# Completion semaphores for the q_table window loads that SP and Activation share in the message pass

A Trainium2 kernel in raw Bass, reviewed for correctness before it was run.

## The reference

~~~python
import numpy as np
import jax
import jax.numpy as jnp
def _softmax(x, axis=-1):
    return jax.nn.softmax(x, axis=axis)
def _gelu(x):
    return jax.nn.gelu(x, approximate=True)
def _silu(x):
    return jax.nn.silu(x)
def _sigmoid(x):
    return jax.nn.sigmoid(x)
def _layernorm(x, axis=-1, eps=1e-05):
    m = jnp.mean(x, axis=axis, keepdims=True)
    v = jnp.var(x, axis=axis, keepdims=True)
    return (x - m) / jnp.sqrt(v + eps)
def _scatter_add(tgt, idx, src, axis=0):
    return tgt.at[idx].add(src)
def _segment_sum(src, seg, n):
    return jax.ops.segment_sum(src, seg, n)
kernel_name = 'mk_gnn_preln_d1_gnn_r8_4cb004'
def setup_inputs(seed: int=0):
    np.random.seed(seed)
    _w = jnp.asarray
    def _rec_inputs():
        import jax
        import jax.numpy as jnp
        _gk = jax.random.key(seed)
        x = -0.0001006 + 1 * jax.random.normal(jax.random.fold_in(_gk, 1), (6250, 96), jnp.float32)
        src = jax.random.randint(jax.random.fold_in(_gk, 2), (100000,), 0, 6250, jnp.int32)
        dst = jnp.minimum((6250 * jax.random.uniform(jax.random.fold_in(_gk, 3), (100000,)) ** 2.0).astype(jnp.int32), 49999)
        _o = jnp.argsort(dst, stable=True)
        src = src[_o]
        dst = dst[_o]
        edge_attr_4 = 0.000714719 + 1.00021 * jax.random.normal(jax.random.fold_in(_gk, 11), (100000, 4), jnp.float32)
        return (x, src, dst, edge_attr_4)
    x, src, dst, edge_attr_4 = _rec_inputs()
    def _L0_gnn_setup():
        import jax, jax.numpy as jnp
        import numpy as np
        EPS = 1e-05
        def _mlp(h, W, b, gamma, beta):
            h = jax.nn.relu(h @ W + b)
            mu = jnp.mean(h, axis=0)
            var = jnp.mean(jnp.square(h - mu), axis=0)
            return gamma * (h - mu) * jax.lax.rsqrt(var + EPS) + beta
        key = jax.random.key(seed)
        ks = jax.random.split(key, 10)
        N, E, C_in, C_out, E_dim = (6250, 100000, 96, 96, 4)
        x = jax.random.normal(ks[0], (N, C_in), dtype=jnp.float32)
        edge_index = jax.random.randint(ks[1], (2, E), 0, N, dtype=jnp.int64)
        edge_attr = jax.random.normal(ks[2], (E, E_dim), dtype=jnp.float32)
        s = lambda fan_in: 1.0 / np.sqrt(fan_in)
        W_node = jax.random.uniform(ks[3], (C_in, C_out), jnp.float32, -s(C_in), s(C_in))
        b_node = jnp.zeros((C_out,), jnp.float32)
        g_node = jnp.ones((C_out,), jnp.float32)
        beta_node = jnp.zeros((C_out,), jnp.float32)
        W_edge = jax.random.uniform(ks[4], (E_dim, C_out), jnp.float32, -s(E_dim), s(E_dim))
        b_edge = jnp.zeros((C_out,), jnp.float32)
        g_edge = jnp.ones((C_out,), jnp.float32)
        beta_edge = jnp.zeros((C_out,), jnp.float32)
        M_in = 2 * C_in + C_out
        W_msg = jax.random.uniform(ks[5], (M_in, C_out), jnp.float32, -s(M_in), s(M_in))
        b_msg = jnp.zeros((C_out,), jnp.float32)
        g_msg = jnp.ones((C_out,), jnp.float32)
        beta_msg = jnp.zeros((C_out,), jnp.float32)
        return dict(x=x, edge_index=edge_index, edge_attr=edge_attr, W_node=W_node, b_node=b_node, g_node=g_node, beta_node=beta_node, W_edge=W_edge, b_edge=b_edge, g_edge=g_edge, beta_edge=beta_edge, W_msg=W_msg, b_msg=b_msg, g_msg=g_msg, beta_msg=beta_msg)
    _L0_gnn_all = _L0_gnn_setup()
    _L0_gnn_in = {k: v for k, v in _L0_gnn_all.items() if k in ('W_node', 'b_node', 'g_node', 'beta_node', 'W_edge', 'b_edge', 'g_edge', 'beta_edge', 'W_msg', 'b_msg', 'g_msg', 'beta_msg')}
    del _L0_gnn_all
    return {'x': x, 'src': src, 'dst': dst, 'edge_attr_4': edge_attr_4, 'L0_gnn_W_node': _L0_gnn_in['W_node'], 'L0_gnn_b_node': _L0_gnn_in['b_node'], 'L0_gnn_g_node': _L0_gnn_in['g_node'], 'L0_gnn_beta_node': _L0_gnn_in['beta_node'], 'L0_gnn_W_edge': _L0_gnn_in['W_edge'], 'L0_gnn_b_edge': _L0_gnn_in['b_edge'], 'L0_gnn_g_edge': _L0_gnn_in['g_edge'], 'L0_gnn_beta_edge': _L0_gnn_in['beta_edge'], 'L0_gnn_W_msg': _L0_gnn_in['W_msg'], 'L0_gnn_b_msg': _L0_gnn_in['b_msg'], 'L0_gnn_g_msg': _L0_gnn_in['g_msg'], 'L0_gnn_beta_msg': _L0_gnn_in['beta_msg']}
def reference(x, src, dst, edge_attr_4, L0_gnn_W_node, L0_gnn_b_node, L0_gnn_g_node, L0_gnn_beta_node, L0_gnn_W_edge, L0_gnn_b_edge, L0_gnn_g_edge, L0_gnn_beta_edge, L0_gnn_W_msg, L0_gnn_b_msg, L0_gnn_g_msg, L0_gnn_beta_msg):
    import jax
    import jax.numpy as jnp
    def _L0_gnn_ref(x, edge_index, edge_attr, W_node, b_node, g_node, beta_node, W_edge, b_edge, g_edge, beta_edge, W_msg, b_msg, g_msg, beta_msg):
        import jax, jax.numpy as jnp
        import numpy as np
        EPS = 1e-05
        def _mlp(h, W, b, gamma, beta):
            h = jax.nn.relu(h @ W + b)
            mu = jnp.mean(h, axis=0)
            var = jnp.mean(jnp.square(h - mu), axis=0)
            return gamma * (h - mu) * jax.lax.rsqrt(var + EPS) + beta
        node_feat = _mlp(x, W_node, b_node, g_node, beta_node)
        edge_feat = _mlp(edge_attr, W_edge, b_edge, g_edge, beta_edge)
        row, col = (edge_index[0], edge_index[1])
        message = jnp.concatenate([x[row], x[col], edge_feat], axis=1)
        message = _mlp(message, W_msg, b_msg, g_msg, beta_msg)
        agg = jax.ops.segment_sum(message, col, num_segments=node_feat.shape[0])
        return agg + node_feat
    edge_index = jnp.stack([src, dst])
    h = jnp.maximum(_layernorm(x, axis=-1), 0.0)
    x = x + _L0_gnn_ref(h, edge_index, edge_attr_4, L0_gnn_W_node, L0_gnn_b_node, L0_gnn_g_node, L0_gnn_beta_node, L0_gnn_W_edge, L0_gnn_b_edge, L0_gnn_g_edge, L0_gnn_beta_edge, L0_gnn_W_msg, L0_gnn_b_msg, L0_gnn_g_msg, L0_gnn_beta_msg)
    return x
_drawn_inputs = setup_inputs
def setup_inputs(seed=0):
    import zlib
    import numpy as np
    out = dict(_drawn_inputs(seed))
    spreads = {'L0_gnn_b_node': (0.0, 0.576),
     'L0_gnn_g_node': (1.0, 0.6),
     'L0_gnn_beta_node': (0.0, 0.8),
     'L0_gnn_b_edge': (0.0, 0.1),
     'L0_gnn_g_edge': (1.0, 0.2),
     'L0_gnn_beta_edge': (0.0, 0.286),
     'L0_gnn_b_msg': (0.0, 0.1),
     'L0_gnn_g_msg': (1.0, 0.2),
     'L0_gnn_beta_msg': (0.0, 0.1)}
    factors = {}
    for name, (base, spread) in spreads.items():
        noise = np.random.default_rng([zlib.crc32(name.encode()), seed]).standard_normal(out[name].shape)
        drawn = base * np.exp(spread * noise) if base else spread * noise
        out[name] = jnp.asarray(drawn.astype(out[name].dtype))
    for name, factor in factors.items():
        out[name] = (out[name] * factor).astype(out[name].dtype)
    return out
~~~

## The kernel before

This version failed with a semaphore race:

~~~text
SemaphoreRace: PE (I-8859) waits for semaphore $169 q_in3 >= 3104, which can be met by SP (I-4352) (incremented it to 3088), SP (I-4357) (incremented it to 3104) and also by Activation (I-7988) (incremented it to 3120), Activation (I-7993) (incremented it to 3136): on hardware the wait may pass after either.
~~~

Parts that the change does not touch are left out, as marked.

~~~python
import concourse.bass as bass
from concourse import mybir
from contextlib import ExitStack
N, E, C, EF = 6250, 100000, 96, 4
P = 128
TILE = P
TPG = 4
GROUP = TPG * TILE
NG = -(-E // GROUP)
NTILES = NG * TPG
LAST_EDGES = E - (NG - 1) * GROUP
LAST_TILES = -(-LAST_EDGES // TILE)
LAST_ROWS = LAST_EDGES - (LAST_TILES - 1) * TILE
EP = NG * GROUP
WIN = 96
NB = -(-(N + WIN) // P)
NP = NB * P
NQ = -(-NB // 4)
EPS = 1e-5
STACK = (("hi", "hi"), ("hi", "mid"), ("hi", "lo"), ("mid", "hi"), ("mid", "mid"), ("lo", "hi"))
EROWS = EF + 1
KROWS = len(STACK) * EROWS
TWIN = 30
REL_T, REL_G = KROWS, KROWS + 3
KX = KROWS + 6
ROWS, ROW_F = EP // 1024, 1024
ROW_LAST = E - (ROWS - 1) * ROW_F
SPLIT_F = EROWS * EP // P
BODY = 4
LOOPS = NG // BODY
RAW = 12
RING = 60
AHEAD = 3
IDX_W = NTILES
LN_CHUNK = 10
RAW_CHUNK = 2
NODE_CHUNK = -(-N // LOOPS)
GEN_WINS = -(-N // WIN)
M1 = C + 1
RAMP_AT = P
WN_AT = RAMP_AT + WIN
BM_AT = WN_AT + 4 * C
VEC_AT = BM_AT + C
HOT_AT = VEC_AT + 7
PACKED = HOT_AT + TWIN + WIN
P1_LOOPS = NG // 8
P1_TAIL = NG % 8 // 2
Q_LOOPS = 3
RAW_LOOPS = 3
P1_PEELED = Q_LOOPS + RAW_LOOPS
MLP_CHUNK = N // (P1_LOOPS + 1)
HW = WIN + C + 1
W_GATHER, W_SCALES, W_DIAG = (8, 4), 9, 2
def graph_layer(nc, x_rows, x_nodes, x_t, src_cols, dst_cols, dst_rows, row_bases, tile_bases, edge_rows, packed, w_edge,
                out_t):
    fp32, bf16, i32 = mybir.dt.float32, mybir.dt.bfloat16, mybir.dt.int32
    ALU, ACT, AX = mybir.AluOpType, mybir.ActivationFunctionType, mybir.AxisListType.X
    p_table = nc.dram_tensor("p_table", (NP, C), fp32, kind="Internal").ap()
    q_table = nc.dram_tensor("q_table", (NP, C), fp32, kind="Internal").ap()
    x_stack = nc.dram_tensor("x_stack", (KX, EP), bf16, kind="Internal").ap()
    with ExitStack() as ctx:
        def sb(name, shape, dt=fp32):
            return ctx.enter_context(nc.sbuf_tensor(name, shape, dt))
        def sem(name):
            return ctx.enter_context(nc.semaphore(name))
# ... lines 66 to 93 left out
        edge_st = sb("edge_st", [C, NG, 6])
        node_st = sb("node_st", [C, P1_LOOPS + 1, 6])
        ln_buf = sb("ln_buf", [P, 2, 6 * (NB + RAW * TPG)])
        ln_st = ln_buf[:, 0, :].rearrange("p (b s) -> p b s", s=6)
        ln_w = ln_buf[:, 1, :].rearrange("p (s b) -> p s b", s=6)
        ident_b = sb("ident_b", [P, P], bf16)
        ones = sb("ones", [P, 1])
        pk = sb("pk", [P, PACKED])
        ident, ramp = pk[:, 0:P], pk[:, RAMP_AT:RAMP_AT + WIN]
        wn, w1, w2 = (pk[:, WN_AT + k * C:WN_AT + (k + 1) * C] for k in range(3))
        w3 = pk[0:C, WN_AT + 3 * C:WN_AT + 4 * C]
        bm_row, vec = pk[0:M1, BM_AT:BM_AT + C], pk[0:C, VEC_AT:VEC_AT + 7]
        we5 = sb("we5", [EROWS, M1])
        we_split = sb("we_split", [EROWS, 3, M1], bf16)
        we_stack = sb("we_stack", [P, P], bf16)
        hot_coef = sb("hot_coef", [P, WIN], bf16)
        sc = sb("sc", [C, 16])
        t_col = sb("t_col", [C, M1])
        fold = sb("fold", [C, M1])
        diag = sb("diag", [C, C])
        s_diag = sb("s_diag", [M1, C])
        bad = sb("bad", [P, 8])
        flag = sb("flag", [1, 1], i32)
        ln_rstd, ln_mean, ln_shift = ln_w[:, 3, :], ln_w[:, 4, :], ln_w[:, 5, :]
        pa = ctx.enter_context(nc.psum_tensor("pa", [P, 2, 512], fp32))
        pb = ctx.enter_context(nc.psum_tensor("pb", [P, 2, 512], fp32))
        pc = ctx.enter_context(nc.psum_tensor("pc", [P, 2, 512], fp32))
        pd = ctx.enter_context(nc.psum_tensor("pd", [P, 2, 512], fp32))
        B_NODE, G_NODE, BT_NODE, G_EDGE, BT_EDGE, G_MSG, BT_MSG = range(7)
        x_in = [sem(f"x_in{c}") for c in range(NB // LN_CHUNK)]
        edge_in = sem("edge_in")
        consts_in = sem("consts_in")
        we_in = sem("we_in")
        dst_in = sem("dst_in")
        src_first = sem("src_first")
        src_in = sem("src_in")
        zeroed = sem("zeroed")
        h_zeroed = sem("h_zeroed")
        rel_ready = sem("rel_ready")
        rel_stored = sem("rel_stored")
        dve_step = sem("dve_step")
        ln_var = sem("ln_var")
        ln_sqrt = sem("ln_sqrt")
        z_ready = sem("z_ready")
        z_turned = sem("z_turned")
        z_scales = sem("z_scales")
        z_by_act = sem("z_by_act")
        h_kept = sem("h_kept")
        p_made = sem("p_made")
        p_kept = sem("p_kept")
        p_stored = sem("p_stored")
        q_made = sem("q_made")
        q_kept = sem("q_kept")
        q_stored = sem("q_stored")
        node_made = sem("node_made")
        node_relu = sem("node_relu")
        node_stat = sem("node_stat")
        split_step = sem("split_step")
        raw_done = [sem(f"raw_done{k}") for k in range(RAW // RAW_CHUNK)]
        agg_zeroed = sem("agg_zeroed")
        stack_stored = sem("stack_stored")
        we_ready = sem("we_ready")
        we_placed = sem("we_placed")
        bad_ready = sem("bad_ready")
        bad_counted = sem("bad_counted")
        flag_ready = sem("flag_ready")
        res_in = sem("res_in")
        sqrt_asked = sem("sqrt_asked")
        sqrt_done = sem("sqrt_done")
        shift_ready = sem("shift_ready")
        shift_made = sem("shift_made")
        p1_x = [sem(f"p1_x{k}") for k in range(4)]
        p1_lin = sem("p1_lin")
        p1_relu = sem("p1_relu")
        p1_stat = sem("p1_stat")
        main_ready = sem("main_ready")
        gather_done = [sem(f"gather_done{k}") for k in range(4)]
        gathered = sem("gathered")
        x_main = [sem(f"x_main{k}") for k in range(2)]
        q_in = [sem(f"q_in{k}") for k in range(4)]
        edge_lin = sem("edge_lin")
        edge_relu = sem("edge_relu")
        hot_lin = sem("hot_lin")
        hot_built = sem("hot_built")
        pre_summed = sem("pre_summed")
        pre_added = sem("pre_added")
        msg_relu = sem("msg_relu")
        win_summed = sem("win_summed")
        win_added = sem("win_added")
        gram_added = sem("gram_added")
        node_added = sem("node_added")
        gen_turn = sem("gen_turn")
        gen_x = sem("gen_x")
        gen_rows = sem("gen_rows")
        gen_claimed = sem("gen_claimed")
        gen_lin = sem("gen_lin")
        gen_relu = sem("gen_relu")
        gen_sum = sem("gen_sum")
        gen_dst = sem("gen_dst")
        gen_pre = sem("gen_pre")
        gen_msg = sem("gen_msg")
        gen_gram = sem("gen_gram")
        gen_hot = sem("gen_hot")
        gen_win = sem("gen_win")
        gen_step = sem("gen_step")
        messages_done = sem("messages_done")
        fold_ready = sem("fold_ready")
        fold_turned = sem("fold_turned")
        diag_kept = sem("diag_kept")
        out_made = sem("out_made")
        out_ready = sem("out_ready")
        out_stored = sem("out_stored")
        N_LN = NB // LN_CHUNK
        N_RAW = RAW // RAW_CHUNK
        N_RAW_EARLY = N_RAW - Q_LOOPS
        def at(i, j):
            return i + j // BODY, j % BODY
        def num(i, j):
            return i * BODY + j
        def exists(i, j):
            return not isinstance(i, int) or 0 <= num(i, j) < NG
        def wait(eng, s, value):
            if not isinstance(value, int) or value > 0:
                eng.wait_ge(s, value)
        def tiles(i, j):
            return LAST_TILES if isinstance(i, int) and num(i, j) == NG - 1 else TPG
        def passes(eng, body):
            body(0)
            with eng.Fori(1, LOOPS - 1) as i:
                body(i)
            body(LOOPS - 1)
        assert MLP_CHUNK * (P1_LOOPS + 1) == N and NQ <= 4 * Q_LOOPS + 1
        assert RAW == 4 * RAW_LOOPS and N_RAW == N_RAW_EARLY + Q_LOOPS
        def p1_passes(eng, body, tail):
            for i in range(P1_PEELED):
                body(i)
            with eng.Fori(P1_PEELED, P1_LOOPS) as i:
                body(i)
            tail(P1_LOOPS)
        def p1_quads(i, k):
            if not isinstance(i, int) or i >= Q_LOOPS:
                return []
            u = 4 * i + k
            return [q for q in (u, u + 1) if q < NQ and (q == u or u == 4 * Q_LOOPS - 1)]
        def p1_raw_turn(i, k):
            return [NQ + 4 * (i - Q_LOOPS) + k] if isinstance(i, int) and Q_LOOPS <= i < P1_PEELED else []
        def p1_raw_table(i, k):
            return [q for t in p1_raw_turn(i, k) for q in (t - 1, t) if q >= NQ and (q < t or t == NQ + RAW - 1)]
        def p1_raw_ln(i):
            return [N_LN + N_RAW_EARLY + i] if isinstance(i, int) and i < Q_LOOPS else []
        def node_cols(i):
            return min(NODE_CHUNK, N - i * NODE_CHUNK) if isinstance(i, int) else NODE_CHUNK
        def quad(q):
            return min(4, NB - 4 * q) if q < NQ else TPG
        def rows_of(q):
            return zn[:, 4 * q:4 * q + quad(q), :] if q < NQ else raw[:, (q - NQ) * TPG:(q - NQ + 1) * TPG, :]
        def h_of(q):
            return h_t[:, 512 * q:512 * q + 128 * quad(q)] if q < NQ else hot_n[:, q % 2, :]
        def turned(q):
            return pb[0:C, q % 2, 0:128 * quad(q)] if q < NQ else pd[0:C, 1, :]
        def ln_blocks(c):
# ... lines 255 to 270 left out
        def _(sp):
# ... lines 272 to 296 left out
            def load_p1(i, units=4):
                for k in range(units):
                    u = i * 4 + k
                    wait(sp, p1_lin, u - 3)
                    sp.dma_start(xs[0:KROWS, k, :], x_stack[0:KROWS, bass.ts(u, 2 * GROUP)]).then_inc(p1_x[k], 16)
                if isinstance(i, int) and 0 < i <= Q_LOOPS:
                    for q in [q for j in range(4) for q in p1_quads(i - 1, j)]:
                        sp.wait_ge(q_kept, q + 1)
                        sp.dma_start(q_table[512 * q:512 * q + 128 * quad(q), :].rearrange("(b p) c -> p b c", p=P),
                                     rows_of(q)).then_inc(q_stored, 16)
            for i in range(P1_PEELED + 1):
# ... lines 308 to 317 left out
            def load_res(i):
                wait(sp, node_added, i)
                n = node_cols(i)
                sp.dma_start(res[:, 0:n], x_t[:, bass.ds(i * NODE_CHUNK, n)]).then_inc(res_in, 16)
            sp.wait_ge(p1_lin, NG // 2)
            sp.wait_ge(q_stored, 16 * NQ)
# ... lines 324 to 327 left out
            with sp.If(outside < 1):
                for g in range(NG):
                    i, j = at(0, g)
                    if g % 2 == 0:
                        wait(sp, hot_lin, g - 2)
                        sp.dma_start(xs[0:KX, j // 2, :], x_stack[:, g * GROUP:(g + 2) * GROUP]).then_inc(
                            x_main[j // 2], 16)
                        _, at_node = nc.values_load_multi_w_load_instructions(
                            bases[0:1, NG + g * TPG:NG + (g + 2) * TPG], [mybir.EngineType.SP], min_val=0,
                            max_val=N - 1,
                            skip_runtime_bounds_check_because="a node of an edge, below N by the kind of input")
                    wait(sp, pre_summed, g - 3)
                    for t in range(2):
                        sp.dma_start(w3q[M1:M1 + TWIN, j, t, :],
                                     q_table[bass.ds(at_node[g % 2 * TPG + t], TWIN), :]).then_inc(q_in[j], 16)
                    if j == BODY - 1:
                        load_res(i)
            with sp.Else():
                with sp.Fori(0, NG) as g:
                    sp.wait_ge(gen_turn, g + 1)
                    sp.dma_start(xs[0:KX, 0, 0:GROUP], x_stack[:, bass.ds(g * GROUP, GROUP)]).then_inc(gen_x, 16)
                    sp.dma_start(gen_i[:, :], dst_cols[:, bass.ds(g * TPG, TPG)]).then_inc(gen_dst, 16)
                    sp.dma_start(src_idx[:, 0:TPG], src_cols[:, bass.ds(g * TPG, TPG)]).then_inc(gen_dst, 16)
                passes(sp, load_res)
            for q in range(NQ):
# ... lines 353 to 357 left out
        def _(pool):
# ... lines 359 to 362 left out
            def row_gather(tile, table, idx, done):
                nc.gpsimd.indirect_dma_start(
                    out=ring[:, tile * C:(tile + 1) * C], out_offset=None, in_=table,
                    in_offset=bass.IndirectOffsetOnAxis(ap=idx, axis=0)).then_inc(done, 16)
            pool.wait_ge(src_first, 16)
            for g in range(RAW):
# ... lines 369 to 387 left out
            with pool.Else():
                pool.wait_ge(q_stored, 16 * NQ)
                pool.wait_ge(p_kept, NQ + RAW)
                with pool.Fori(0, NG) as g:
# ... lines 392 to 394 left out
                    for t in range(TPG):
                        row_gather(t, p_table, src_idx[:, t:t + 1], gen_rows)
                        row_gather(TPG + t, q_table, gen_i[:, t:t + 1], gen_rows)
        @block.scalar
        def _(act):
# ... lines 400 to 431 left out
                                                bias=ln_shift[:, b0 + b:b0 + b + 1],
                                                scale=ln_rstd[:, b0 + b:b0 + b + 1])
                last.then_inc(z_by_act, 1)
                if c + 1 < N_LN:
                    ln_root(c + 1)
                if c > 0:
                    keep_quads(c - 1)
                if c == N_LN - 2:
                    split(0)
                if c == N_LN - 1:
                    keep_quads(c)
            split(1)
            split(2)
            for c in range(N_LN, N_LN + N_RAW_EARLY):
                ln_root(c)
            act.wait_ge(we_ready, 1)
            for k, (_, part) in enumerate(STACK):
                act.dma_start(we_stack[k * EROWS:(k + 1) * EROWS, 0:M1],
                              we_split[:, ("hi", "mid", "lo").index(part), :]).then_inc(we_placed, 16)
            act.wait_ge(p_stored, 16 * NQ)
            act.wait_ge(split_step, 5)
            def p1_unit(i, k):
                u = i * 4 + k
                act.wait_ge(p1_lin, u + 1)
                wait(act, p1_stat, u - 1)
                nc.scalar.activation(r_sb[0:C, k % 2, :], (pa, pb)[k % 2][0:C, :, :].rearrange("c a b -> c (a b)"),
                                     ACT.Relu).then_inc(p1_relu, 1)
                if k == 1:
                    for c in p1_raw_ln(i):
                        ln_root(c)
                for q in p1_raw_turn(i, k):
                    keep_h(q)
                for q in p1_raw_table(i, k):
                    keep_p(q)
                for q in p1_quads(i, k):
                    act.wait_ge(q_made, q + 1)
                    nc.scalar.copy(rows_of(q).rearrange("p b c -> p (b c)"),
                                   pc[:, q % 2, 0:C * quad(q)]).then_inc(q_kept, 1)
            def p1_body(i, units=4):
                for k in range(units):
                    p1_unit(i, k)
                act.wait_ge(node_made, i + 1)
                nc.scalar.activation(node_t[:, bass.ds(i * MLP_CHUNK, MLP_CHUNK)], pd[0:C, 0, 0:MLP_CHUNK], ACT.Relu,
                                     bias=vec[:, B_NODE:B_NODE + 1]).then_inc(node_relu, 1)
            p1_passes(act, p1_body, lambda i: p1_body(i, P1_TAIL))
            act.wait_ge(sqrt_asked, 1)
            nc.scalar.sqrt(sc[:, 4:6], sc[:, 2:4]).then_inc(sqrt_done, 1)
            act.wait_ge(flag_ready, 1)
            outside = act.value_load(flag[0:1, 0:1], min_val=0, max_val=2 * P)
            act.wait_ge(main_ready, 1)
            with act.If(outside < 1):
                def keep_edges(i, j):
                    i, j = at(i, j)
                    if not exists(i, j):
                        return
                    g, n = num(i, j), tiles(i, j) * TILE
                    act.wait_ge(edge_lin, g + 1)
                    wait(act, pre_summed, g - 1)
                    nc.scalar.activation(r_sb[:, j % 2, 0:n], pa[:, j % 2, 0:n], ACT.Relu).then_inc(edge_relu, 1)
                def keep_messages(i, j):
                    i, j = at(i, j)
                    if not exists(i, j):
                        return
                    g, n = num(i, j), tiles(i, j)
                    wait(act, win_summed, g - 3)
                    act.wait_ge(pre_added, g + 1)
                    nc.scalar.activation(hm[:, j, 0:n, WIN:WIN + C],
                                         pc[:, j % 2, 0:n * C].rearrange("p (t c) -> p t c", c=C),
                                         ACT.Relu).then_inc(msg_relu, 1)
                def load_q(i, j):
                    i, j = at(i, j)
                    if not exists(i, j):
                        return
                    g = num(i, j)
                    wait(act, pre_summed, g - 3)
                    _, at_node = nc.values_load_multi_w_load_instructions(
                        bases[0:1, bass.ds(g * TPG + NG + 2, 2)], [mybir.EngineType.Activation], min_val=0, max_val=N - 1,
                        skip_runtime_bounds_check_because="a node of an edge, below N by the kind of input")
                    for t in range(2, tiles(i, j)):
                        act.dma_start(w3q[M1:M1 + TWIN, j, t, :],
                                      q_table[bass.ds(at_node[t - 2], TWIN), :]).then_inc(q_in[j], 16)
                act.wait_ge(q_stored, 16 * NQ)
                for g in range(BODY):
                    load_q(0, g)
                keep_edges(0, 0)
                keep_edges(0, 1)
                keep_messages(0, 0)
                def fast(i):
                    for j in range(BODY):
                        keep_edges(i, j + 2)
                        keep_messages(i, j + 1)
                        load_q(i, j + BODY)
                passes(act, fast)
            with act.Else():
                with act.Fori(0, NG) as g:
                    act.wait_ge(gen_lin, g + 1)
                    nc.scalar.activation(r_sb[0:M1, 0, 0:GROUP], pa[0:M1, 0, :], ACT.Relu).then_inc(gen_relu, 1)
                    act.wait_ge(gen_pre, g + 1)
                    nc.scalar.activation(hm[:, 0, :, WIN:WIN + C],
                                         pc[:, 0, 0:TPG * C].rearrange("p (t c) -> p t c", c=C),
                                         ACT.Relu).then_inc(gen_msg, 1)
            act.wait_ge(sqrt_asked, 2)
            nc.scalar.sqrt(sc[:, 12:13], sc[:, 11:12]).then_inc(sqrt_done, 1)
        @block.tensor
        def _(pe):
            pe.wait_ge(consts_in, 16)
            def turn(q):
                chunk = max(c for c in range(N_LN + N_RAW) if q in ln_quads(c))
                pe.wait_ge(z_ready, chunk + 1)
                if ln_by_act(chunk):
                    pe.wait_ge(z_by_act, chunk + 1)
                wait(pe, h_kept, q - 1 if q < NQ else q)
                for b in range(quad(q)):
                    last = nc.tensor.transpose(turned(q)[:, 128 * b:128 * b + 128], rows_of(q)[:, b, :], ident[:, :])
                last.then_inc(z_turned, 1)
            def table(q, w, made):
                for b in range(quad(q)):
                    last = nc.tensor.matmul(pc[:, q % 2, C * b:C * b + C], h_of(q)[:, 128 * b:128 * b + 128], w[:, :],
                                            start=True, stop=True)
                last.then_inc(made, 1)
            turn(0)
            pe.wait_ge(h_zeroed, 16)
            for q in range(NQ):
                if q + 1 < NQ:
                    turn(q + 1)
                pe.wait_ge(h_kept, q + 1)
                wait(pe, p_kept, q - 1)
                table(q, w1, p_made)
                if q == NQ - 1:
                    pe.wait_ge(bad_ready, 1)
                    nc.tensor.matmul(pd[0:1, 0, 0:4], ones[:, :], bad[:, 4:8], start=True,
                                     stop=True).then_inc(bad_counted, 1)
            pe.wait_ge(p_kept, NQ)
            pe.wait_ge(we_placed, 16 * len(STACK))
            def p1_unit(i, k):
                u = i * 4 + k
                pe.wait_ge(p1_x[k], i * 16 + 16)
                wait(pe, p1_relu, u - 1)
                for half in range(2):
                    last = nc.tensor.matmul((pa, pb)[k % 2][0:M1, half, :], we_stack[:, 0:M1],
                                            xs[:, k, half * GROUP:(half + 1) * GROUP], start=True, stop=True)
                last.then_inc(p1_lin, 1)
                for q in p1_raw_turn(i, k):
                    turn(q)
                for q in p1_raw_table(i, k):
                    pe.wait_ge(h_kept, q + 1)
                    pe.wait_ge(p_kept, q - 1)
                    pe.wait_ge(q_kept, NQ)
                    table(q, w1, p_made)
                for q in p1_quads(i, k):
                    wait(pe, q_kept, q - 1)
                    table(q, w2, q_made)
            def p1_body(i, units=4):
                for k in range(units):
                    p1_unit(i, k)
                wait(pe, node_relu, i)
                nc.tensor.matmul(pd[0:C, 0, 0:MLP_CHUNK], wn, h_t[:, bass.ds(i * MLP_CHUNK, MLP_CHUNK)],
                                 start=True, stop=True).then_inc(node_made, 1)
            p1_passes(pe, p1_body, lambda i: p1_body(i, P1_TAIL))
            pe.wait_ge(shift_ready, 1)
            nc.tensor.matmul(pd[0:M1, 0, 0:C], t_col[:, :], w3[:, :], start=True, stop=True).then_inc(shift_made, 1)
            def keep_clock(n):
                for _ in range(n):
                    nc.tensor.matmul(pa[:, 1, :], ident_b[:, :], xs[:, 1, 0:GROUP], start=True, stop=True)
            pe.wait_ge(flag_ready, 1)
            outside = pe.value_load(flag[0:1, 0:1], min_val=0, max_val=2 * P)
            pe.wait_ge(main_ready, 1)
            with pe.If(outside < 1):
                def edges(i, j):
                    i, j = at(i, j)
                    if not exists(i, j):
                        return
                    g, n = num(i, j), tiles(i, j)
                    if j % 2 == 0:
                        pe.wait_ge(x_main[j // 2], i * 16 + 16)
                    wait(pe, edge_relu, g - 1)
                    nc.tensor.matmul(pa[:, j % 2, 0:n * TILE], we_stack[:, :],
                                     xs[:, j // 2, j % 2 * GROUP:j % 2 * GROUP + n * TILE],
                                     start=True, stop=True).then_inc(edge_lin, 1)
                    wait(pe, hot_built, g - 1)
                    for t in range(n):
                        at_edge = j % 2 * GROUP + t * TILE
                        last = nc.tensor.matmul(pb[:, j % 2, t * WIN:(t + 1) * WIN],
                                                xs[:, j // 2, at_edge:at_edge + TILE], hot_coef[:, :],
                                                start=True, stop=True)
                    last.then_inc(hot_lin, 1)
                def products(i, j):
                    i, j = at(i, j)
                    if not exists(i, j):
                        return
                    g, n = num(i, j), tiles(i, j)
                    pe.wait_ge(edge_relu, g + 1)
                    pe.wait_ge(q_in[j], i * (16 * TPG) + 16 * n)
                    wait(pe, msg_relu, g - 1)
                    for t in range(n):
                        last = nc.tensor.matmul(pc[:, j % 2, t * C:(t + 1) * C], r_sb[:, j % 2, t * TILE:(t + 1) * TILE],
                                                w3q[:, j, t, :], start=True, stop=True)
                    last.then_inc(pre_summed, 1)
                def window_sum(i, j):
                    g, n = num(i, j), tiles(i, j)
                    pe.wait_ge(msg_relu, g + 1)
                    wait(pe, win_added, g - 1)
                    pe.wait_ge(hot_built, g + 1)
                    for t in range(n):
                        last = nc.tensor.matmul(pd[0:M1, j % 2, 0:HW], hm[:, j, t, WIN:HW], hm[:, j, t, :],
                                                start=(t == 0), stop=(t == n - 1))
                    last.then_inc(win_summed, 1)
                edges(0, 0)
                edges(0, 1)
                products(0, 0)
                def fast(i):
                    for j in range(BODY):
                        edges(i, j + 2)
                        products(i, j + 1)
                        if isinstance(i, int) and num(i, j) >= NG - 2:
                            keep_clock(W_GATHER[num(i, j) - (NG - 2)])
                        window_sum(i, j)
                passes(pe, fast)
            with pe.Else():
                with pe.Fori(0, NG) as g:
                    pe.wait_ge(gen_turn, g + 1)
                    pe.wait_ge(gen_x, g * 16 + 16)
                    nc.tensor.matmul(pa[0:M1, 0, :], we_stack[:, 0:M1], xs[:, 0, 0:GROUP],
                                     start=True, stop=True).then_inc(gen_lin, 1)
                    pe.wait_ge(gen_relu, g + 1)
                    for t in range(TPG):
                        last = nc.tensor.matmul(pc[:, 0, t * C:(t + 1) * C], r_sb[0:M1, 0, t * TILE:(t + 1) * TILE],
                                                w3q[0:M1, 0, 0, :], start=True, stop=True)
                    last.then_inc(gen_sum, 1)
                    pe.wait_ge(gen_msg, g + 1)
                    for t in range(TPG):
                        last = nc.tensor.matmul(pd[0:M1, 1, 0:M1], hm[:, 0, t, WIN:HW], hm[:, 0, t, WIN:HW],
                                                start=(t == 0), stop=(t == TPG - 1))
                    last.then_inc(gen_gram, 1)
                    with pe.Fori(0, GEN_WINS) as w:
                        pe.wait_ge(gen_hot, g * GEN_WINS + w + 1)
                        for t in range(TPG):
                            last = nc.tensor.matmul(pd[0:M1, 0, 0:WIN], hm[:, 0, t, WIN:HW], hm[:, 0, t, 0:WIN],
                                                    start=(t == 0), stop=(t == TPG - 1))
                        last.then_inc(gen_win, 1)
            keep_clock(W_SCALES)
            pe.wait_ge(fold_ready, 1)
            nc.tensor.transpose(pa[0:M1, 0, 0:C], fold[:, :], ident[0:C, 0:C]).then_inc(fold_turned, 1)
            keep_clock(W_DIAG)
            pe.wait_ge(diag_kept, 1)
            pe.wait_ge(messages_done, 1)
            for q in range(NQ):
                wait(pe, out_ready, q - 3)
                nc.tensor.matmul(out_bank(q), s_diag[:, :], agg[:, 512 * q:512 * q + nodes(q)],
                                 start=True, stop=True).then_inc(out_made, 1)
        @block.vector
        def _(dve):
            steps = [0]
            def link(ins):
                steps[0] += 1
                ins.then_inc(dve_step, 1)
                dve.wait_ge(dve_step, steps[0])
            V = nc.vector
            V.memset(zeros[:, :], 0.0).then_inc(zeroed, 1)
            V.memset(ones[:, :], 1.0)
            V.memset(t_col[:, :], 0.0)
            V.memset(we_stack[:, :], 0.0)
            V.memset(xs[:, :, :], 0.0)
            V.memset(hot_coef[:, :], 0.0)
            V.memset(gram[:, :], 0.0)
            V.memset(hot_n[:, :, :], 0.0)
            V.memset(bad[:, :], 0.0)
            def ln_stats(c):
                rows, b0, n = ln_blocks(c)
                if c < N_LN:
                    dve.wait_ge(x_in[c], 16)
                else:
                    dve.wait_ge(raw_done[c - N_LN], 16 * RAW_CHUNK * TPG)
# ... lines 705 to 743 left out
            V.tensor_copy(we_split[:, 2, :], we5[:, :]).then_inc(we_ready, 1)
            V.tensor_copy(we_stack[0:KX, M1:M1 + TWIN], pk[0:KX, HOT_AT:HOT_AT + TWIN])
            V.tensor_copy(hot_coef[0:KX, :], pk[0:KX, HOT_AT + TWIN:HOT_AT + TWIN + WIN])
            dve.wait_ge(dst_in, 48)
            for k, (at_base, n_base, window) in enumerate(((0, 8, TWIN), (8, 2, WIN))):
                steps_f = ROW_F // n_base
                link(V.tensor_tensor(rel.rearrange("p (b f) -> p b f", b=n_base),
# ... lines 751 to 774 left out
            def p1_body(i, units=4):
                for k in range(units):
                    u = i * 4 + k
                    dve.wait_ge(p1_relu, u + 1)
                    for half in range(2):
                        n = LAST_EDGES if isinstance(i, int) and 2 * u + half == NG - 1 else GROUP
                        last = V.bn_stats(edge_st[:, bass.ds(u * 2 + half, 1), :].rearrange("c a s -> c (a s)"),
                                          r_sb[0:C, k % 2, half * GROUP:half * GROUP + n])
                    last.then_inc(p1_stat, 1)
# ... lines 784 to 788 left out
                dve.wait_ge(node_relu, i + 1)
                V.bn_stats(node_st[:, bass.ds(i, 1), :].rearrange("c a s -> c (a s)"),
                           node_t[:, bass.ds(i * MLP_CHUNK, MLP_CHUNK)]).then_inc(node_stat, 1)
            p1_passes(dve, p1_body, lambda i: p1_body(i, P1_TAIL))
            dve.wait_ge(node_stat, P1_LOOPS + 1)
# ... lines 794 to 819 left out
            def add_node(i):
                n = node_cols(i)
                part = node_t[:, bass.ds(i * NODE_CHUNK, n)]
                dve.wait_ge(res_in, i * 16 + 16)
                V.scalar_tensor_tensor(part, part, sc[:, 10:11], res[:, 0:n], ALU.mult,
                                       ALU.add).then_inc(node_added, 1)
            outside = dve.value_load(flag[0:1, 0:1], min_val=0, max_val=2 * P)
            with dve.If(outside < 1):
# ... lines 828 to 836 left out
                def add_gathered(i, j):
# ... lines 838 to 843 left out
                    V.tensor_tensor(pc[:, j % 2, 0:n], pc[:, j % 2, 0:n],
                                    ring[:, bass.ds((g % RING) * (TPG * C), n)], ALU.add).then_inc(pre_added, 1)
                def add_sums(i, j, base):
                    g, n = num(i, j), tiles(i, j)
# ... lines 848 to 850 left out
                    wait(dve, win_added, g)
                    V.tensor_tensor(agg[:, bass.ds(base, WIN)], agg[:, bass.ds(base, WIN)], pd[0:M1, j % 2, 0:WIN],
                                    ALU.add).then_inc(win_added, 1)
                for j in range(2):
                    build_hot(0, j)
                add_gathered(0, 0)
                def fast(i):
                    for j in range(BODY):
                        base = dve.value_load(bases[0:1, bass.ds(num(i, j), 1)], min_val=0, max_val=N - 1)
                        build_hot(i, j + 2)
                        add_gathered(i, j + 1)
# ... lines 862 to 868 left out
            with dve.Else():
                dve.wait_ge(src_in, 16)
                dve.sem_inc(gen_turn, 1)
                with dve.Fori(0, NG) as g:
# ... lines 873 to 884 left out
                    with dve.Fori(0, GEN_WINS) as w:
# ... lines 886 to 889 left out
                        V.tensor_scalar(far4[:, :], far4[:, :], -float(WIN), None, ALU.add).then_inc(gen_step, 1)
                        V.tensor_tensor(agg[:, bass.ds(w * WIN, WIN)], agg[:, bass.ds(w * WIN, WIN)],
                                        pd[0:M1, 0, 0:WIN], ALU.add).then_inc(gen_step, 1)
                        dve.wait_ge(gen_step, g * per + w * 2 + 5)
# ... lines 894 to 919 left out
def kernel(**inputs):
# ... lines 921 to 947 left out
    for k, name in enumerate(("b_node", "g_node", "beta_node", "g_edge", "beta_edge", "g_msg", "beta_msg")):
        packed[:C, VEC_AT + k] = w[name]
    for at, rel, n in ((HOT_AT, REL_T, TWIN), (HOT_AT + TWIN, REL_G, WIN)):
        w_at = _np.arange(n)
        low = (1 - w_at * w_at) % 64
# ... lines 953 to 975 left out
    for name in list(arrays):
        a = arrays["in_" + name] = _np.ascontiguousarray(arrays.pop(name))
        args.append(nc.dram_tensor("in_" + name, a.shape, _mybir.dt.from_np(a.dtype), kind="ExternalInput").ap())
    args.append(nc.dram_tensor("out_t", (C, N), _mybir.dt.float32, kind="ExternalOutput").ap())
# ... lines 980 to 983 left out
~~~

## The change

In the main pass, each group of four edge tiles needs four 30-row windows of `q_table` in `w3q`; SP fetches tiles 0 and 1 and Activation fetches tiles 2 and 3. The change gives the Activation loads their own semaphores, `q_by_act[0..3]`, so that each counter is raised by one queue only. PE then waits for the SP count and, where the group has more than two tiles, for the Activation count before it multiplies.

~~~diff
--- before.py
+++ after.py
@@ -170,8 +170,9 @@
         gather_done = [sem(f"gather_done{k}") for k in range(4)]
         gathered = sem("gathered")
         x_main = [sem(f"x_main{k}") for k in range(2)]
         q_in = [sem(f"q_in{k}") for k in range(4)]
+        q_by_act = [sem(f"q_by_act{k}") for k in range(4)]
         edge_lin = sem("edge_lin")
         edge_relu = sem("edge_relu")
         hot_lin = sem("hot_lin")
         hot_built = sem("hot_built")
@@ -508,9 +509,9 @@
                         bases[0:1, bass.ds(g * TPG + NG + 2, 2)], [mybir.EngineType.Activation], min_val=0, max_val=N - 1,
                         skip_runtime_bounds_check_because="a node of an edge, below N by the kind of input")
                     for t in range(2, tiles(i, j)):
                         act.dma_start(w3q[M1:M1 + TWIN, j, t, :],
-                                      q_table[bass.ds(at_node[t - 2], TWIN), :]).then_inc(q_in[j], 16)
+                                      q_table[bass.ds(at_node[t - 2], TWIN), :]).then_inc(q_by_act[j], 16)
                 act.wait_ge(q_stored, 16 * NQ)
                 for g in range(BODY):
                     load_q(0, g)
                 keep_edges(0, 0)
@@ -620,9 +621,11 @@
                     if not exists(i, j):
                         return
                     g, n = num(i, j), tiles(i, j)
                     pe.wait_ge(edge_relu, g + 1)
-                    pe.wait_ge(q_in[j], i * (16 * TPG) + 16 * n)
+                    pe.wait_ge(q_in[j], i * 32 + 32)
+                    if n > 2:
+                        pe.wait_ge(q_by_act[j], i * 32 + 16 * (n - 2))
                     wait(pe, msg_relu, g - 1)
                     for t in range(n):
                         last = nc.tensor.matmul(pc[:, j % 2, t * C:(t + 1) * C], r_sb[:, j % 2, t * TILE:(t + 1) * TILE],
                                                 w3q[:, j, t, :], start=True, stop=True)
~~~

## The check

The check is the build for the chip, then a run in the instruction-level simulator with its race detector on. The run must end, and the outputs must be finite and agree with the reference within bounds. The ways it can end:

A. it passes
B. a data race: two accesses to the same memory (SBUF, PSUM or DRAM) that nothing orders, a PSUM bank conflict among them
C. a semaphore race: a wait that different increments can meet, or an increment or clear that is not ordered with a wait and can change what the wait sees
D. deadlock or hang: instructions wait on each other for ever, whether the build finds the cycle, the simulator stops, or the run times out
E. NaN or inf turns up in an output or on the way
F. wrong values: finite, but they differ from the reference by more than the check allows
G. a read of memory that was never written or still holds another tile's data, or an access out of bounds
H. the build refuses the kernel: no space, an operand or instruction that the hardware rules do not allow, or a check of the builder such as low-precision accumulation
I. the chip stops the program with an error

## The review, before the run

**Sizes.** NG = 196, LOOPS = 49, BODY = 4. The last group (g = 195, i = 48, j = 3) has 160 edges, so `tiles` gives 2 for it when `i` is a Python int.

**SP counts.** SP unrolls `for g in range(NG)` and always issues `for t in range(2)`, so `q_in[j]` rises by 32 per trip and ends at 49 × 32 = 1568. PE waits for `i * 32 + 32`, which is 1568 at i = 48. Each wait needs both loads of its trip, the last group included.

**Activation counts.** `load_q(0, g)` covers trip 0 and `fast(0)` covers trip 1. The `Fori(1, 48)` covers trips 2 to 48, and `fast(48)` finds trip 49 absent through `exists`. Each trip issues two DMAs, so `q_by_act[j]` stands at 32(i+1) after trip i. PE waits for `i * 32 + 16 * (n - 2)`, which is 32i + 32 for n = 4.

**The odd trip.** Group 195 is loaded from loop value i = 47, where `i` is a register. `tiles` therefore returns 4, and Activation issues two loads that the group does not need. This explains the 3120 and 3136 in the earlier message: the surplus loads could satisfy a wait meant for SP's loads. Now they land on `q_by_act[3]` (1536 to 1568), on which PE waits for nothing more. `products(48, 3)` runs with an int `i`, so n = 2, `if n > 2` skips the wait, and the matmuls read only t = 0 and 1. The surplus bytes in `w3q[.., 3, 2:4, :]` have no reader in the code shown.

**Increment against wait.** A load for group g starts only after `wait(..., pre_summed, g - 3)` on either queue. That means PE has finished `products(g-4)`, the previous user of the slot, and so has passed its waits. Neither counter can run a trip ahead of a pending wait. Both DMAs of a trip are required together, so in-flight sharing by one queue is harmless. The Trainium skill's "DMA: Bandwidth & Descriptors" warns that a later DMA's early completions can fill a shared count; here each wait that PE makes on these counters demands the whole in-flight set.

**w3q reuse.** The same `pre_summed` wait orders the overwrite after the last read. SP and Activation write different t. The surplus load for g = 195 waits for `pre_summed >= 192`, so group 191 has finished with slot 3.

**q_table.** Both engines wait for `q_stored` at 16 × NQ. A base of at most 6249 plus 30 rows stays under NP = 6400, and all 6400 rows are stored, so the surplus loads read initialised rows in range. The index `g * TPG + NG + 2` with count 2 ends at 979, matching NG + NTILES = 980 bases.

**Deadlock.** Activation's `load_q(i, j + BODY)` needs `products(g)`. PE issues that one slot earlier, after the messages of g-2, which Activation has already produced. The new wait asks for loads issued four groups earlier. No cycle appears.

**Other branch.** The `Else` path uses neither counter, and `outside` selects the same side on all engines.

**Build.** About 106 named semaphores, against the 256 on the core, of which some are reserved. The two new wait values are affine in `i`, like those beside them. Register pressure on PE hardly changes.

**Numerics.** The operands, shapes and matmul order are unchanged; only completion tracking differs.

**Least trust.** The final two Activation loads are never awaited. If the end of the kernel clears `q_by_act3`, or demands that every DMA be observed, that increment is unordered with it. The fold, scale and output stages still follow, so the loads should land long before the end, and no visible line touches their bytes again. The rest of the tail lies beyond the point of the earlier report and is only partly shown, but this change does not touch it.

Chances: A 0.83, B 0.03, C 0.06, D 0.02, E 0.01, F 0.02, G 0.01, H 0.015, I 0.005.
Forecast: A

## The result

The version failed with a semaphore race.

~~~text
SemaphoreRace: The program ends on core 0 but no engine of the core is ordered after these semaphore increments. Wait for each on core 0 before the program ends (a plain Pool drain also waits for Pool's own DMAs):
  semaphore $173 q_by_act3: Activation (I-7988) (incremented it to 1552), Activation (I-7993) (incremented it to 1568)
~~~

## The repair

A later version passed the same check. Against the failing version:

~~~diff
--- before.py
+++ after.py
@@ -502,19 +502,19 @@
                 def load_q(i, j):
                     i, j = at(i, j)
                     if not exists(i, j):
                         return
                     g = num(i, j)
                     wait(act, pre_summed, g - 3)
                     _, at_node = nc.values_load_multi_w_load_instructions(
                         bases[0:1, bass.ds(g * TPG + NG + 2, 2)], [mybir.EngineType.Activation], min_val=0, max_val=N - 1,
                         skip_runtime_bounds_check_because="a node of an edge, below N by the kind of input")
-                    for t in range(2, tiles(i, j)):
+                    for t in range(2, TPG):
                         act.dma_start(w3q[M1:M1 + TWIN, j, t, :],
                                       q_table[bass.ds(at_node[t - 2], TWIN), :]).then_inc(q_by_act[j], 16)
                 act.wait_ge(q_stored, 16 * NQ)
                 for g in range(BODY):
                     load_q(0, g)
                 keep_edges(0, 0)
                 keep_edges(0, 1)
                 keep_messages(0, 0)
                 def fast(i):
@@ -617,20 +617,19 @@
                                                 start=True, stop=True)
                     last.then_inc(hot_lin, 1)
                 def products(i, j):
                     i, j = at(i, j)
                     if not exists(i, j):
                         return
                     g, n = num(i, j), tiles(i, j)
                     pe.wait_ge(edge_relu, g + 1)
                     pe.wait_ge(q_in[j], i * 32 + 32)
-                    if n > 2:
-                        pe.wait_ge(q_by_act[j], i * 32 + 16 * (n - 2))
+                    pe.wait_ge(q_by_act[j], i * 32 + 32)
                     wait(pe, msg_relu, g - 1)
                     for t in range(n):
                         last = nc.tensor.matmul(pc[:, j % 2, t * C:(t + 1) * C], r_sb[:, j % 2, t * TILE:(t + 1) * TILE],
                                                 w3q[:, j, t, :], start=True, stop=True)
                     last.then_inc(pre_summed, 1)
                 def window_sum(i, j):
                     g, n = num(i, j), tiles(i, j)
                     pe.wait_ge(msg_relu, g + 1)
                     wait(pe, win_added, g - 1)
~~~

## Which parts matter

Each of these was run through the same check:

- only the part of the repair at lines 511 to 511 (from `for t in range(2, tiles(i, j)):`) of the failing version: failed with a semaphore race, as before
- only the part of the repair at lines 626 to 627 (from `if n > 2:`) of the failing version: passed the check

## Why

**The fault.** `q_by_act[3]` receives two increments that no engine ever waits for. Two sites decide how many loads the last group has, and they disagree:

- Activation issues `for t in range(2, tiles(i, j)):`
- PE waits with `if n > 2:` and `pe.wait_ge(q_by_act[j], i * 32 + 16 * (n - 2))`

Both use `tiles`, which returns `LAST_TILES` only when `isinstance(i, int) and num(i, j) == NG - 1`. Otherwise it returns `TPG`, which is 4.

**The numbers.** NG is 196 and LOOPS is 49. The last group is g = 195, which is trip 48, j = 3. It has 160 edges, so `LAST_TILES` is 2.

Activation reaches this group through `load_q(i, j + BODY)` one trip early. The call is made from `fast` with i = 47 and j = 3, inside `eng.Fori(1, LOOPS - 1)`. There `i` is a register value, so `tiles` gives 4 and the loop issues t = 2 and t = 3. The peeled `fast(48)` would ask for trip 49, and `exists` returns early.

Over 49 trips the counter rises by 32 each time and ends at 1568.

PE reaches the group through `products(i, j + 1)` from the peeled `fast(48)` with j = 2. There `i` is an int, so n = 2 and `if n > 2:` omits the wait when the program is emitted. PE's last wait on `q_by_act[3]` is the one for trip 47, at 47 × 32 + 32 = 1536.

The two further increments bring the counter to 1552 and then 1568, exactly the values in the message. No other shown code waits on this semaphore, so no engine is ordered after the two loads when the program ends. For j = 0, 1 and 2 the last trip has n = 4 and PE waits for 1568, so only `q_by_act3` is named.

**What the change did achieve.** The earlier report concerned `q_in3 >= 3104`, a wait that SP's or Activation's increments could meet. Separate counters removed that ambiguity. The surplus loads existed before as well: the shared counter reached 3136 while PE waited for 3104. Their increments had been part of the ambiguous wait, and now they stand alone.

**The repair.** The PE line `pe.wait_ge(q_by_act[j], i * 32 + 32)`, without the condition, is the cure. At trip 48 it asks for 1568, which the loads already issued will reach. PE is then ordered after both loads before its last `products`. The run with only this part passed.

This is a real ordering of DMA completions, not a way of hiding them from the checker. It does make PE wait for two windows that it does not multiply, because the matmul loop still runs over n = 2.

The Activation line `for t in range(2, TPG):` has no part in it. It differs from the old line only if `load_q` is called with an int `i` for group 195, and that never happens: int calls load trips 0 and 1, or are rejected as trip 49. It emits the same two loads as before. The run with only this part failed as before. Its value is to state the true count in the source.

Leaving out the surplus loads, by peeling one more trip of `fast` on Activation, should also remove the fault (not run), provided that PE keeps the conditional wait: the repaired line asks for 1568, which the counter would then never reach.

**Not settled.** The end-of-program rule is known only from the message. No run shows when the two loads land relative to the end.

## On a chip

Harm on a chip is unlikely but not excluded, and nothing shown measures it. By the code, the two loads read stored rows of `q_table` and write `w3q` slots that no later shown line reads, and the fold, scale and output stages still follow them, though nothing orders them. If an increment did land after the program's end, it could disturb a later use of that counter, since the Trainium skill's "DMA: Bandwidth & Descriptors" asks that a DMA semaphore be 0 at its first use.

## The review in hindsight

The review found the exact spot and nearly the whole message. It wrote that the surplus loads "land on `q_by_act[3]` (1536 to 1568), on which PE waits for nothing more", and under least trust that "The final two Activation loads are never awaited." It even named the rule that fired, a demand that every DMA be observed, yet gave C only 0.06 and chose A.

The step that went wrong is "The fold, scale and output stages still follow, so the loads should land long before the end". That is an argument from time. No line was quoted that orders any engine after those two increments, and none is shown. The companion argument, that the surplus bytes "have no reader in the code shown", is true, but it closes only the question of data. A DMA that nobody reads still raises a semaphore.

The totals were already in the review: Activation raises the counter to 1568, and PE's highest wait for j = 3 is 1536. For `q_in` it checked the end value against the last wait, 1568 against 1568. The same comparison for `q_by_act[3]` gives a remainder of 32 and should have been left as an open fault.

## What to carry to other kernels

When a DMA stream gets its own semaphore, compare its final count with the highest value any engine waits for, per semaphore and with the peeled trips included; the race detector reports increments that no engine is ordered after when the program ends, even if nobody reads the data. Where a helper answers differently for a Python int and a loop register, evaluate it at producer and consumer for the same group, because a prefetch reaches that group from an earlier trip. "It will have landed by then" is not an ordering; some engine must be ordered after the last increment, here by a wait for the full count.
